# A change to a kernel

A Trainium2 kernel in raw Bass. Each change is traced through the code before it is run; then its result is given, and at the end why.

## The inputs

From the reference program:

~~~python
kernel_name = 'mk_vit_tower_cls_d4_tok_img768_r4_af86bf'
~~~

The reference program's inputs, by name, type and shape:

~~~text
x: float32 [64, 64, 64, 3]
cls_tok: float32 [1, 1, 192]
L0_tok_W: float32 [768, 192]
L0_tok_b: float32 [192]
L0_tok_pos_emb: float32 [16, 192]
L0_attn_qkv_w: float32 [576, 192]
L0_attn_qkv_b: float32 [576]
L0_attn_proj_w: float32 [192, 192]
L0_attn_proj_b: float32 [192]
L0_attn_q_norm_w: float32 [16]
L0_attn_k_norm_w: float32 [16]
L0_ffn_norm1_w: float32 [192]
L0_ffn_w_qkv: float32 [192, 1152]
L0_ffn_w_out: float32 [768, 192]
L0_ffn_norm2_w: float32 [192]
L0_ffn_w_router: float32 [192, 16]
L0_ffn_w_gate_up: float32 [16, 192, 768]
L0_ffn_w_down: float32 [16, 384, 192]
L1_attn_A_real: float32 [192, 64]
L1_attn_A_imag: float32 [192, 64]
L1_attn_B_mat: float32 [192, 64]
L1_attn_C_mat: float32 [192, 64]
L1_attn_log_delta: float32 [192]
L1_ffn_w1: float32 [768, 192]
L1_ffn_b1: float32 [768]
L1_ffn_alpha_w1: float32 [768]
L1_ffn_alpha_a1: float32 [192]
L1_ffn_w2: float32 [192, 768]
L1_ffn_b2: float32 [192]
L1_ffn_alpha_w2: float32 [192]
L1_ffn_alpha_a2: float32 [768]
L2_attn_qkv_w: float32 [576, 192]
L2_attn_qkv_b: float32 [576]
L2_attn_qkv_B: float32 [576, 192]
L2_attn_proj_w: float32 [192, 192]
L2_attn_proj_b: float32 [192]
L2_attn_proj_B: float32 [192, 192]
L2_ffn_moe0_W1: float32 [192, 768]
L2_ffn_moe0_b1: float32 [768]
L2_ffn_moe0_W2: float32 [768, 192]
L2_ffn_moe0_b2: float32 [192]
L2_ffn_A1_W: float32 [5, 192, 768]
L2_ffn_A1_b: float32 [5, 768]
L2_ffn_A2_W: float32 [5, 768, 192]
L2_ffn_A2_b: float32 [5, 192]
L2_ffn_G_W: float32 [6, 192, 2]
L2_ffn_mids: int32 [64]
L3_attn_sp_w: float32 [16, 192]
L3_attn_sp_b: float32 [16]
L3_attn_in_w: float32 [576, 192]
L3_attn_in_b: float32 [576]
L3_attn_out_w: float32 [192, 192]
L3_attn_out_b: float32 [192]
L3_attn_qw: float32 []
L3_ffn_Wg: float32 [192, 4]
L3_ffn_bg: float32 [4]
L3_ffn_W1: float32 [4, 192, 768]
L3_ffn_b1: float32 [4, 768]
L3_ffn_W2: float32 [4, 768, 192]
L3_ffn_b2: float32 [4, 192]
~~~

## The kernel

This version passes the check below. Parts that the changes do not touch are left out, as marked.

~~~python
from contextlib import ExitStack
import numpy as np
import concourse.bass as bass
from concourse import mybir
from concourse.alu_op_type import AluOpType as ALU
F32 = mybir.dt.float32
BF16 = mybir.dt.bfloat16
I32 = mybir.dt.int32
U32 = mybir.dt.uint32
ACT = mybir.ActivationFunctionType
AX_X = mybir.AxisListType.X
B = 64
NP = 16
N = NP + 1
# ... lines 15 to 23 left out
GI = 8
GPC = IC // GI
NG = B // GI
GW = GI * N
# ... lines 28 to 35 left out
KVH = 3
WD = 64
# ... lines 38 to 45 left out
MASKED = -1e30
# ... lines 47 to 49 left out
    def sb(self, name, shape, dt=F32):
        return self.ctx.enter_context(self.nc.sbuf_tensor(name, shape, dt))
# ... lines 52 to 78 left out
class Norm:
    def __init__(self, env, name, x, done, counts, var_banks=(1,) * NC, left=0):
        self.env, self.x, self.done, self.counts, self.var_banks = env, x, done, counts, list(var_banks)
# ... lines 82 to 99 left out
        nc, env = self.env.nc, self.env
# ... lines 101 to 103 left out
    def centre(self, dve, c):
        nc, env = self.env.nc, self.env
        dve.wait_ge(self.mean_ready, c + 1)
        nc.vector.tensor_tensor(chunk(self.x, c), chunk(env.h, c), env.ps[self.mean_bank][0:HD, None, 0:CW].broadcast_to([HD, 2, CW]),
                                ALU.subtract).then_inc(self.centred, 1)
    def square(self, act, c):
        nc, env = self.env.nc, self.env
# ... lines 111 to 115 left out
        nc, env = self.env.nc, self.env
# ... lines 117 to 124 left out
    def rstd(self, act, c):
        nc, env = self.env.nc, self.env
# ... lines 127 to 131 left out
        nc.scalar.activation(env.rs[:, c % 2], env.rs[:, c % 2], ACT.Exp, scale=-0.5).then_inc(self.rstd_ready, 1)
    def scale(self, dve, c):
        nc, env = self.env.nc, self.env
# ... lines 135 to 146 left out
        self.env, self.region, self.name, self.dram = env, region, name, dram
        self.allocate()
    def sb(self, n, shape, dt=F32):
        return self.region.enter_context(self.env.nc.sbuf_tensor(f"{self.name}_{n}", shape, dt))
# ... lines 151 to 166 left out
class WideWeights(Weights):
    def allocate(self):
        self.wq, self.wk = self.sb("wq", [HD, 2, QH * WD]), self.sb("wk", [HD, 2, KVH * 2 * WD])
        self.wv, self.wo = self.sb("wv", [HD, 2, KVH * WD]), self.sb("wo", [128, QH // 2, D])
# ... lines 171 to 226 left out
def complex_product(link, V, out_re, out_im, a_re, a_im, b_re, b_im, tmp):
    link(V.tensor_tensor(out_re, a_re, b_re, ALU.mult))
    link(V.tensor_tensor(tmp, a_im, b_im, ALU.mult))
    link(V.tensor_tensor(out_re, out_re, tmp, ALU.subtract))
# ... lines 231 to 233 left out
class Response:
    def __init__(self, env, region, dram):
        nc = env.nc
        def sb(n, shape):
            return region.enter_context(nc.sbuf_tensor("response_" + n, shape, F32))
        self.env, self.prm_dram, self.steps = env, dram["prm"], 0
# ... lines 240 to 246 left out
    def on_scalar(self, act):
        nc, d, t = self.env.nc, self.d, self.t
        act.wait_ge(self.dve_step, 2)
        nc.scalar.activation(d[:, :, 1], d[:, :, 0], ACT.Exp, scale=-1.0).then_inc(self.act_step, 1)
# ... lines 251 to 253 left out
        nc.scalar.activation(t[:, 0], t[:, 0], ACT.Exp).then_inc(self.act_step, 1)
# ... lines 255 to 257 left out
    def on_vector(self, dve):
# ... lines 259 to 268 left out
        link(V.tensor_scalar(d[:, :, 4], d[:, :, 2], 1.0, None, ALU.subtract))
        link(V.tensor_tensor(d[:, :, 4], d[:, :, 1], d[:, :, 4], ALU.subtract))
# ... lines 271 to 282 left out
        link(V.tensor_scalar(t[:, 2], t[:, 2], ROUND, None, ALU.subtract))
# ... lines 284 to 288 left out
        link(V.tensor_tensor(t[:, 4], t[:, 4], t[:, 5], ALU.subtract))
# ... lines 290 to 298 left out
    def first_taps(self):
# ... lines 300 to 306 left out
        link(V.tensor_scalar(t[:, 1], abr, 1.0, None, ALU.subtract))
# ... lines 308 to 312 left out
    def first_power(self):
# ... lines 314 to 317 left out
        link(V.tensor_tensor(y[:, :, 1], y[:, :, 1], t[:, 5], ALU.subtract))
# ... lines 319 to 323 left out
    def next_power(self, i):
        V, link, t, tw, sq = self.env.nc.vector, self.link, self.t, self.tw, self.sq
        link(V.tensor_tensor(t[:, 1], tw[:, i], tw[:, i], ALU.mult))
        link(V.tensor_tensor(t[:, 1], t[:, 1], sq[:, i], ALU.subtract))
        link(V.tensor_tensor(tw[:, i + 1], t[:, 1], sq[:, i], ALU.subtract))
        link(V.tensor_tensor(sq[:, i + 1], sq[:, i], sq[:, i], ALU.mult))
        self.power_ready.append(self.dve_steps)
    def on_pool(self, pool, part):
# ... lines 332 to 336 left out
        for i, at, n in (((0, 2, 1), (0, 3, 1), (1, 4, 2), (1, 6, 2)), ((2, 8, 4), (2, 12, 4), (3, 16, 1)))[part]:
# ... lines 338 to 342 left out
            step(V.tensor_tensor(y[:, :, at:at + n], y[:, :, at:at + n], z[:, :, 0:n], ALU.subtract))
        if part == 1:
            pool.sem_inc(self.ready, 1)
    def sum_up(self, dve):
        dve.wait_ge(self.ready, 1)
        self.env.nc.vector.reduce_sum(self.env.taps[:], self.y[:], AX_X)
def stage_tokens(env, patches, w, pos, response, ahead=()):
# ... lines 350 to 440 left out
def stage_narrow_attention(env, name, weights, rms=False, quantum=False, response=None, ahead=(), before=None, left=0, first_rms=None, router=None):
    nc = env.nc
    x, ps = env.x, env.ps
    HP = HN + 1 if quantum else HN
    keys_on_vector = rms or quantum
    with ExitStack() as ctx:
        def sb(n, shape, dt=F32):
            return ctx.enter_context(nc.sbuf_tensor(name + "_" + n, shape, dt))
# ... lines 449 to 455 left out
        vt = sb("vt", [HH * N, 2, GI, 2, HD])
        p = sb("p", [128, 2, 2, HP * N])
        pt = sb("pt", [HH * N, 2, 4, 128])
        mx = sb("mx", [128, 2, 2, HP])
        sm = sb("sm", [128, 2, 2, HP])
# ... lines 461 to 487 left out
        FV = GI // 2 + (1 if quantum else 0)
        scored, vt_ready, vt_evicted = sem("scored"), sem("vt_ready"), sem("vt_evicted")
        maxed, shifted, expd, summed, inverted = (sem(n) for n in ("maxed", "shifted", "expd", "summed", "inverted"))
# ... lines 491 to 506 left out
        def _(pe):
# ... lines 508 to 545 left out
            def scores(g):
# ... lines 547 to 549 left out
                if g >= 1:
                    pe.wait_ge(shifted, g)
                for i in range(GI):
                    i16 = (g % GPC) * GI + i
# ... lines 554 to 561 left out
                for i in range(GI if quantum else 0):
                    i16 = (g % GPC) * GI + i
# ... lines 564 to 568 left out
            def turn_values(g):
# ... lines 570 to 574 left out
                for f in range(GI // 2):
# ... lines 576 to 578 left out
                    for i in range(2):
                        for a in range(2):
                            o = (2 * i + a) * HD
                            last = nc.tensor.transpose(ps[5 + n % 2][0:HH * N, o:o + HD],
                                                       vx[:, c % 2, a, (g % GPC) * GI + 2 * f + i, :], env.ident[0:HD, 0:HD])
                    last.then_inc(vt_ready, 1)
                if quantum:
                    n = g * FV + FV - 1
                    pe.wait_ge(vt_evicted, n - 1)
                    for f in range(2):
                        for a in range(2):
                            o = (g * GI + 4 * f) * N
# ... lines 591 to 593 left out
            def turn_weights(g):
                pe.wait_ge(expd, g + 1)
# ... lines 596 to 605 left out
            def weigh(g):
# ... lines 607 to 612 left out
                for i in range(GI):
# ... lines 614 to 749 left out
        def _(act):
# ... lines 751 to 775 left out
            def take_norms(n):
# ... lines 777 to 780 left out
                fn, arg = ((ACT.Ln, {"bias": tiny[:, 0:1]}), (ACT.Exp, {"scale": 0.5}),
                           (ACT.Ln, {"bias": tiny[:, 1:2]}), (ACT.Exp, {"scale": -1.0}))[n]
# ... lines 783 to 789 left out
            def head_rms(t):
# ... lines 791 to 795 left out
                nc.scalar.activation(rrs[:, t % 2], rrs[:, t % 2], ACT.Exp, scale=-0.5).then_inc(head_rstd, 1)
            def take_values(g):
                for f in range(GI // 2):
# ... lines 799 to 811 left out
            def exponent(g):
                act.wait_ge(shifted, g + 1)
                nc.scalar.activation(p[:, g % 2], p[:, g % 2], ACT.Exp, scale=HW ** -0.5).then_inc(expd, 1)
# ... lines 815 to 837 left out
            if quantum:
                act.wait_ge(gate_in, 16)
                nc.scalar.activation(gate[:, 0:1], gate[:, 0:1], ACT.Exp, scale=-1.0).then_inc(gate_step, 1)
# ... lines 841 to 929 left out
        def _(dve):
# ... lines 931 to 953 left out
            def shift(g):
                s = ps[4][:, 0:2 * HN * N].rearrange("p (f h k) -> p f h k", f=2, k=N)
                pg = p[:, g % 2].rearrange("p f (h k) -> p f h k", k=N)
                dve.wait_ge(scored, g + 1)
                if g >= 2:
                    dve.wait_ge(pt_ready, g - 1)
                if quantum:
                    dve.wait_ge(ov_squared, g + 1)
                    V.tensor_tensor(pg[:, :, HN], osq[:, g % 2, :, 0], osq[:, g % 2, :, 1], ALU.add).then_inc(fid_ready, 1)
                V.reduce_max(mx[:, g % 2, :, 0:HN], s, AX_X).then_inc(maxed, 1)
                if quantum:
                    dve.wait_ge(fid_ready, g + 1)
                    V.reduce_max(mx[:, g % 2, :, HN], pg[:, :, HN], AX_X).then_inc(maxed, 1)
                    dve.wait_ge(maxed, 2 * g + 2)
                    V.tensor_tensor(pg[:, :, HN], pg[:, :, HN], mx[:, g % 2, :, HN, None].broadcast_to([128, 2, N]), ALU.subtract)
                else:
                    dve.wait_ge(maxed, g + 1)
                V.tensor_tensor(pg[:, :, 0:HN], s, mx[:, g % 2, :, 0:HN, None].broadcast_to([128, 2, HN, N]), ALU.subtract)\
                    .then_inc(shifted, 1)
            def total(g):
                pg = p[:, g % 2].rearrange("p f (h k) -> p f h k", k=N)
                dve.wait_ge(expd, g + 1)
                V.reduce_sum(sm[:, g % 2], pg, AX_X).then_inc(summed, 1)
                dve.wait_ge(summed, g + 1)
                V.reciprocal(sm[:, g % 2], sm[:, g % 2]).then_inc(inverted, 1)
                dve.wait_ge(inverted, g + 1)
                if quantum:
                    if g >= 2:
                        dve.wait_ge(qt_ready, g // GPC)
                    for f in range(2):
                        V.scalar_tensor_tensor(px[:, g % 2, f], p[:, g % 2, f, None, HN * N:HP * N].broadcast_to([128, 4, N]),
                                               sm[:, g % 2, f, HN:HP], gated_mask[:, :, None].broadcast_to([128, 4, N]),
                                               ALU.mult, ALU.mult).then_inc(spread, 1)
            def scale_context(g):
# ... lines 988 to 990 left out
                V.tensor_tensor(ct[:, g % 2].rearrange("p f (h d) -> p f h d", d=HW),
                                ps[1][:, 0:2 * D].rearrange("p (f h d) -> p f h d", f=2, d=HW),
                                sm[:, g % 2, :, 0:HN, None].broadcast_to([128, 2, HN, HW]), ALU.mult).then_inc(ct_scaled, 1)
# ... lines 994 to 1026 left out
            for c in range(NC):
# ... lines 1028 to 1030 left out
                if c == 0:
                    shift(0)
                if c >= 1:
                    ln.centre(dve, c - 1)
                shift(2 * c + 1)
# ... lines 1036 to 1043 left out
                if c >= 1:
                    ln.scale(dve, c - 1)
                if not more and first_rms is not None:
                    first_rms.scale(dve, 0)
                scale_context(2 * c + 1)
                if not more and first_rms is not None:
                    first_rms.scale(dve, 1)
                if rms and more:
                    head_scale(c + 1, 2)
                    head_scale(c + 1, 3)
                if more:
                    spread_values(c + 1)
                    shift(2 * c + 2)
                for m in range(2):
                    dve.wait_ge(o_proj, 2 * c + m + 1)
                    hc = chunk(env.h, c)[:, m]
                    V.scalar_tensor_tensor(hc, ps[1 - m][0:HD, 0:CW], ob[:, m:m + 1], hc,
                                           ALU.add, ALU.add).then_inc(added, 1)
            if not left:
                ln.centre(dve, L)
                ln.scale(dve, L)
        return ln
class Rms:
    def __init__(self, env, name, src, dst, w, bank, ready_src=None, per_chunk=1, early=False):
        self.bank = env.ps[bank]
        new_sem = env.handed_sem if early else env.sem
        self.env, self.src, self.dst, self.w, self.ready_src, self.per_chunk = env, src, dst, w, ready_src, per_chunk
        self.squared = new_sem(name + "_squared")
        self.mean_ready = new_sem(name + "_mean_ready")
        self.log_mean = new_sem(name + "_log_mean")
        self.factor_ready = new_sem(name + "_factor_ready")
        self.ready = new_sem(name + "_ready")
    def square(self, act, c):
        nc, env = self.env.nc, self.env
        if self.ready_src is not None:
            act.wait_ge(self.ready_src, self.per_chunk * (c + 1))
        if c >= 2:
            act.wait_ge(self.mean_ready, c - 1)
        nc.scalar.activation(self.sq[:, c % 2], chunk(self.src, c), ACT.Square).then_inc(self.squared, 1)
    def mean(self, pe, c):
        nc, env = self.env.nc, self.env
        pe.wait_ge(self.squared, c + 1)
        if c > 0:
            pe.wait_ge(self.log_mean, c)
        for a in range(2):
            last = nc.tensor.matmul(self.bank[0:HD, 0:CW], env.mean_w, self.sq[:, c % 2, a], start=a == 0, stop=a == 1)
        last.then_inc(self.mean_ready, 1)
    def factor(self, act, c):
        nc, env = self.env.nc, self.env
        act.wait_ge(self.mean_ready, c + 1)
        if c >= 2:
            act.wait_ge(self.ready, 2 * (c - 1))
        nc.scalar.activation(self.rs[:, c % 2], self.bank[0:HD, 0:CW], ACT.Ln, bias=env.rms_eps[0:HD, :]).then_inc(self.log_mean, 1)
        act.wait_ge(self.log_mean, c + 1)
        nc.scalar.activation(self.rs[:, c % 2], self.rs[:, c % 2], ACT.Exp, scale=-0.5).then_inc(self.factor_ready, 1)
    def scale(self, dve, c):
        nc = self.env.nc
        dve.wait_ge(self.factor_ready, c + 1)
        for a in range(2):
            nc.vector.scalar_tensor_tensor(chunk(self.dst, c)[:, a], chunk(self.src, c)[:, a], self.w[0:HD, a:a + 1],
                                           self.rs[:, c % 2], ALU.mult, ALU.mult).then_inc(self.ready, 1)
def stage_wide_attention(env, name, weights, n1, before, router, ahead=()):
    nc = env.nc
    x, x2, ps = env.x, env.x2, env.ps
    JQ = QH // 2
    R = JQ * N
    KC = KVH * N
    KS = KVH * SLOT
    TQK = JQ + KVH
    NT = TQK + 2
    RB = 4
    with ExitStack() as ctx:
        def sb(n, shape, dt=F32):
            return ctx.enter_context(nc.sbuf_tensor(name + "_" + n, shape, dt))
        def sem(n):
            return env.sem(name + "_" + n)
        wq, wk, wv, wo, w_in = weights.wq, weights.wk, weights.wv, weights.wo, weights.w_in
        raw = sb("raw", [128, RB, CW])
        swp = sb("swapped", [128, RB, CW])
        q = sb("q", [128, 2, IC, R])
# ... lines 1124 to 1130 stand in the diff
        pt = sb("pt", [KS, 2, 2, GI, R])
        cx = sb("cx", [128, 2, JQ, CW])
        rsq2, rrs2 = sb("rsq2", [HD, 2, 2, CW]), sb("rrs2", [HD, 2, CW])
        added = sem("added")
        L = NC - 1
        n1.bank, n1.ready_src = ps[0], before.ready
        before.mean_bank = before.var_banks[L] = 1
        n2 = Rms(env, name + "_n2", x, x2, cols(env, "n2w"), 1, added, 2)
        n2.sq, n2.rs = rsq2, rrs2
        zeroed, projected, taken, swapped, sin_done, cos_done, turned = (
            sem(n) for n in ("zeroed", "projected", "taken", "swapped", "sin_done", "cos_done", "turned"))
        scored, masked, maxed, shifted, expd, summed, inverted, normed = (
            sem(n) for n in ("scored", "masked", "maxed", "shifted", "expd", "summed", "inverted", "normed"))
        filled, moved, out_ready, h_added = (sem(n) for n in ("filled", "moved", "out_ready", "h_added"))
        FG = 1 + 6
        FC = GPC * FG
        def fill_of(g, j):
            base = FC * (g // GPC)
            return base + g % GPC if j == 0 else base + GPC + (FG - 1) * (g % GPC) + j - 1
        block = ctx.enter_context(nc.Block())
        @block.sync
        def _(sp):
            for w in ahead:
                w.load(sp)
        @block.tensor
        def _(pe):
            def project(c, t):
                if t == 0:
                    pe.wait_ge(n1.ready, 2 * (c + 1))
                if t >= 2:
                    pe.wait_ge(taken, NT * c + t - 1)
                    if c == 0 and t - 2 < TQK:
                        pe.wait_ge(cos_done, t - 1)
                elif c == 1:
                    pe.wait_ge(taken, NT)
                elif c >= 2:
                    pe.wait_ge(added, 2 * (c - 2) + t + 1)
                if t < TQK:
                    w, at, rows = (wq, 128 * t, 128) if t < JQ else (wk, 128 * (t - JQ), 128)
                else:
                    w, at, rows = (wv, 0, 2 * WD) if t == TQK else (wv, 2 * WD, WD)
                for a in range(2):
                    last = nc.tensor.matmul(ps[2 + t % 2][0:rows, 0:CW], w[:, a, at:at + rows],
                                            chunk(x2, c)[:, a], start=a == 0, stop=a == 1)
                last.then_inc(projected, 1)
            def scores(g):
                c = g // GPC
                pe.wait_ge(turned, TQK * (c + 1))
                if g >= 1:
                    pe.wait_ge(masked, g)
                for i in range(GI):
                    i16 = (g % GPC) * GI + i
                    for e in range(2):
                        last = nc.tensor.matmul(ps[4 + e][0:R, i * KC:(i + 1) * KC], q[e * WD:(e + 1) * WD, c % 2, i16, :],
                                                k[e * WD:(e + 1) * WD, c % 2, :, i16 * N:(i16 + 1) * N], start=True, stop=True)
                last.then_inc(scored, 1)
            def bank(g, j):
                n = fill_of(g, j)
                if n >= 2:
                    pe.wait_ge(moved, n - 1)
                return ps[6 + n % 2]
            def turn_values(g):
                c = g // GPC
                pe.wait_ge(taken, NT * (c + 1))
                to = bank(g, 0)
                for i in range(GI):
                    last = nc.tensor.transpose(to[0:KS, i * WD:(i + 1) * WD],
                                               vs[:, c % 2, (g % GPC) * GI + i].rearrange("p g k -> p (g k)"), env.ident[0:WD, 0:WD])
                last.then_inc(filled, 1)
            def weigh(g, u):
                if u == 0:
                    pe.wait_ge(normed, g + 1)
                if u < 4:
                    to, e = bank(g, 1 + u), u % 2
                    for i in range(4):
                        last = nc.tensor.transpose(to[0:KS, i * R:(i + 1) * R],
                                                   p[:, g % 2, e, 4 * (u // 2) + i].rearrange("p g k -> p (g k)"), env.ident[0:R, 0:R])
                else:
                    j = u - 4
                    pe.wait_ge(moved, fill_of(g, 2 + 2 * j) + 1)
                    to = bank(g, 1 + u)
                    for i in range(4):
                        for e in range(2):
                            last = nc.tensor.matmul(to[e * WD:(e + 1) * WD, i * R:(i + 1) * R], vt[:, g % 2, 4 * j + i, :],
                                                    pt[:, g % 2, e, 4 * j + i, :], start=True, stop=True)
                last.then_inc(filled, 1)
            def project_out(c, parts):
                pe.wait_ge(moved, fill_of(GPC * c + GPC - 1, 6) + 1)
                for m in parts:
                    if c + 1 < NC:
                        pe.wait_ge(taken, NT * (c + 2))
                    else:
                        pe.wait_ge(added, 2 * (c - 1) + m + 1)
                    for j in range(JQ):
                        last = nc.tensor.matmul(ps[2 + m][0:HD, 0:CW], wo[:, j, m * HD:(m + 1) * HD], cx[:, c % 2, j],
                                                start=j == 0, stop=j == JQ - 1)
                    last.then_inc(out_ready, 1)
            pe.wait_ge(w_in, 64)
            for t in range(NT):
                project(0, t)
                if t == 1:
                    before.mean(pe, L)
                if t == 4:
                    before.var(pe, L)
                if t >= 1:
                    env.idle_products(1, 6, 256)
            scores(0)
            turn_values(0)
            for c in range(NC):
                more = c + 1 < NC
                if more:
                    project(c + 1, 0)
                else:
                    env.idle_products(1, 0)
                scores(2 * c + 1)
                turn_values(2 * c + 1)
                if c >= 1:
                    n2.mean(pe, c - 1)
                if not more:
                    env.idle_products(3, 0)
                if more:
                    project(c + 1, 1)
                if c + 2 < NC:
                    n1.mean(pe, c + 2)
                for u in range(6):
                    weigh(2 * c, u)
                    if more:
                        project(c + 1, 2 + u)
                if not more:
                    pe.wait_ge(router.small_in, 16)
                    pe.wait_ge(n2.ready, 2 * c)
                    env.route_early(pe, router, x2, 0, 0, EARLY)
                for u in range(6):
                    weigh(2 * c + 1, u)
                    if more and 8 + u < NT:
                        project(c + 1, 8 + u)
                project_out(c, (0,))
                if more:
                    scores(2 * c + 2)
                    turn_values(2 * c + 2)
                project_out(c, (1,))
            env.idle_products(1, 6)
            n2.mean(pe, NC - 1)
            env.idle_products(3, 6)
        @block.scalar
        def _(act):
            def take(c, t):
                n = NT * c + t
                act.wait_ge(projected, n + 1)
                if t < TQK:
                    r = TQK * c + t
                    if r >= RB:
                        act.wait_ge(turned, r - RB + 1)
                    nc.scalar.activation(raw[:, r % RB], ps[2 + t % 2][:, 0:CW], ACT.Copy).then_inc(taken, 1)
                else:
                    if c >= 2 and t == TQK:
                        act.wait_ge(filled, fill_of(GPC * (c - 2) + GPC - 1, 0) + 1)
                    for v in range(2 if t == TQK else 1):
                        last = nc.scalar.activation(vs[:, c % 2, :, 2 * (t - TQK) + v, 0:N],
                                                    ps[2 + t % 2][v * WD:(v + 1) * WD, 0:CW].rearrange("p (i k) -> p i k", k=N), ACT.Copy)
                    last.then_inc(taken, 1)
            def take_values(g):
                n = fill_of(g, 0)
                act.wait_ge(filled, n + 1)
                if g >= 2:
                    act.wait_ge(filled, fill_of(g - 2, 6) + 1)
# ... lines 1297 to 1303 stand in the diff
                if u < 4:
                    nc.scalar.activation(pt[:, g % 2, u % 2, 4 * (u // 2):4 * (u // 2) + 4].rearrange("p i r -> p (i r)"),
                                         ps[6 + n % 2][0:KS, 0:4 * R], ACT.Copy).then_inc(moved, 1)
                else:
                    if c >= 2:
                        act.wait_ge(out_ready, 2 * (c - 1))
                    o = ((g % GPC) * GI + 4 * (u - 4)) * N
                    nc.scalar.activation(cx[:, c % 2, :, o:o + 4 * N].rearrange("p j (i n) -> p i j n", n=N),
                                         ps[6 + n % 2][:, 0:4 * R].rearrange("p (i j n) -> p i j n", i=4, j=JQ), ACT.Copy).then_inc(moved, 1)
            act.preload_act_table_set("natural_log_exp_and_others")
            for t in range(NT):
                if t == TQK:
                    act.wait_ge(zeroed, 1)
                take(0, t)
                if t == 3:
                    before.square(act, L)
                if t == 5:
                    before.rstd(act, L)
            for c in range(NC):
                more = c + 1 < NC
                take_values(2 * c)
                exponent(2 * c)
                if c >= 1:
                    n2.square(act, c - 1)
                if more:
                    take(c + 1, 0)
                take_values(2 * c + 1)
                if c + 2 < NC:
                    n1.square(act, c + 2)
                if c >= 1:
                    n2.factor(act, c - 1)
                if more:
                    take(c + 1, 1)
                if c + 2 < NC:
                    n1.factor(act, c + 2)
                for u in range(6):
                    move_weighed(2 * c, u)
                    if more:
                        take(c + 1, 2 + u)
                    if u == 2:
                        exponent(2 * c + 1)
                for u in range(6):
                    move_weighed(2 * c + 1, u)
                    if more and 8 + u < NT:
                        take(c + 1, 8 + u)
            n2.square(act, NC - 1)
            n2.factor(act, NC - 1)
        @block.gpsimd
        def _(pool):
            pool.memset(vs[:, :, :, :, N:], 0.0).then_inc(zeroed, 1)
            def table(tab):
                return tab[:, None, :].broadcast_to([128, IC, N])
            def by_token(ap):
                return ap.rearrange("p (i n) -> p i n", n=N)
            def turn(c):
                for t in range(TQK):
                    r = TQK * c + t
                    pool.wait_ge(swapped, r + 1)
                    if c > 0:
                        nc.gpsimd.tensor_tensor(by_token(raw[:, r % RB]), by_token(raw[:, r % RB]), table(env.cos), ALU.mult).then_inc(cos_done, 1)
                    nc.gpsimd.tensor_tensor(by_token(swp[:, r % RB]), by_token(swp[:, r % RB]), table(env.sin), ALU.mult).then_inc(sin_done, 1)
            turn(0)
            pool.memset(p[:], 0.0).then_inc(zeroed, 1)
            for c in range(NC):
                if c + 1 < NC:
                    turn(c + 1)
                pool.wait_ge(added, 2 * c + 2)
                nc.gpsimd.tensor_tensor(chunk(env.h, c), chunk(env.h, c), chunk(x, c), ALU.add).then_inc(h_added, 1)
            pool.wait_ge(h_added, NC)
        @block.vector
        def _(dve):
            def swap(c, t):
                r = TQK * c + t
                dve.wait_ge(taken, NT * c + t + 1)
                nc.vector.stream_shuffle(swp[:, r % RB], raw[:, r % RB], [i ^ 1 for i in range(32)]).then_inc(swapped, 1)
                if c == 0:
                    dve.wait_ge(swapped, r + 1)
                    nc.vector.tensor_tensor(raw[:, r % RB].rearrange("p (i n) -> p i n", n=N),
                                            ps[2 + t % 2][:, 0:CW].rearrange("p (i n) -> p i n", n=N),
                                            env.cos[:, None, :].broadcast_to([128, IC, N]), ALU.mult).then_inc(cos_done, 1)
            def turn(c, t):
                r = TQK * c + t
                dve.wait_ge(cos_done, r + 1)
                dve.wait_ge(sin_done, r + 1)
                if c >= 2 and t == 0:
                    dve.wait_ge(scored, GPC * (c - 1))
                if t < JQ:
                    nc.vector.tensor_tensor(q[:, c % 2, :, t * N:(t + 1) * N], raw[:, r % RB].rearrange("p (i n) -> p i n", n=N),
                                            swp[:, r % RB].rearrange("p (i n) -> p i n", n=N), ALU.add).then_inc(turned, 1)
                else:
# ... lines 1394 to 1417 stand in the diff
                swap(0, t)
                if t >= 1:
                    turn(0, t - 1)
                if t == 2:
                    before.centre(dve, L)
                if t == 6:
                    before.scale(dve, L)
            turn(0, TQK - 1)
            dve.wait_ge(zeroed, 2)
# ... lines 1427 to 1436 stand in the diff
                if c >= 1:
                    n2.scale(dve, c - 1)
                if more:
                    swap(c + 1, 2)
                    turn(c + 1, 1)
                normalise(2 * c + 1)
                if more:
                    for t in range(3, TQK):
                        swap(c + 1, t)
                        turn(c + 1, t - 1)
                    turn(c + 1, TQK - 1)
                if c + 2 < NC:
                    n1.scale(dve, c + 2)
                for m in range(2):
                    if m == 1 and more:
                        shift(2 * c + 2)
                    dve.wait_ge(out_ready, 2 * c + m + 1)
                    xc = chunk(x, c)[:, m]
                    nc.vector.tensor_tensor(xc, ps[2 + m][0:HD, 0:CW], xc, ALU.add).then_inc(added, 1)
            n2.scale(dve, NC - 1)
            dve.wait_ge(n2.ready, 2 * NC)
def stage_routed_ffn(env, name, router, experts, src, E, K, TL, norm_out, load_experts=False, out=None):
    nc = env.nc
    ps = env.ps
    top2 = K == 2
    RT = 128
    NR = -(-T // RT)
    LAST = T - (NR - 1) * RT
    FN = EF if top2 else FF
    NH = FN // 128
    BW = 384
    HF = FN // BW
    KU = [HD if top2 else HD + 1, HD]
    assert TL * RT >= T * K + E * (RT - 1) - RT + 1 and TL % 2 == 0
    with ExitStack() as ctx:
        def sb(n, shape, dt=F32):
            return ctx.enter_context(nc.sbuf_tensor(name + "_" + n, shape, dt))
        def sem(n):
            return env.sem(name + "_" + n)
        wr, wu, wd = router.wr, experts.wu, experts.wd
        chosen = sb("chosen", [RT, NR, E])
        lg, pr, t1, t2 = (sb(n, [RT, NR, E]) for n in ("lg", "pr", "t1", "t2"))
        picked, place = sb("picked", [RT, K, NR, E]), sb("place", [RT, K, NR, E])
        before = sb("before", [RT, NR + 1, E])
        r0, r2 = sb("r0", [RT, NR]), sb("r2", [RT, K, NR])
        cnt = sb("cnt", [RT, 4, E])
        tile_cmp, tile_sum, tile_expert = sb("tile_cmp", [1, TL, E]), sb("tile_sum", [1, TL]), sb("tile_expert", [1, TL], I32)
        WIDTH = D if top2 else 2 * D
        LISTS = 2 if top2 else 1
        xtok = sb("xtok", [RT, K, NR, WIDTH])
        xs = sb("xs", [RT, 2, WIDTH])
        back, taken = sb("back", [RT, TL], U32), sb("taken", [RT, TL], U32)
        number, in_tile, lane = (sb(n, [RT, K, NR]) for n in ("number", "in_tile", "lane"))
        xf = sb("xf", [KU[0], 2, 2, RT])
        hid = sb("hid", [RT, 2, FN])
        hidt = sb("hidt", [128, 2, NH, RT])
        ys = sb("ys", [RT, 2, D])
        yb = [xtok[:, k, :, 0:D] for k in range(K)]
        if top2:
            share = sb("share", [RT, 2, NR])
            top8, at8, at = sb("top8", [RT, NR, 8]), sb("at8", [RT, NR, 8], U32), sb("at", [RT, K, NR])
            gs = sb("gs", [RT, 2, BW])
            part, weight = sb("part", [RT, TL]), sb("weight", [RT, K, NR])
            second = sb("second", [RT, TL])
            spare = xtok[:, 1].rearrange("p t d -> p (t d)")
            listed = spare[:, 0:K * NR * LISTS * TL].rearrange("p (k t l i) -> p k t l i", k=K, t=NR, l=LISTS)
            here = spare[:, K * NR * LISTS * TL:K * NR * (LISTS + 1) * TL].rearrange("p (k t i) -> p k t i", k=K, t=NR)
            at_lane = experts.wd[:, E - 4:E].rearrange("p e j d -> p (e j d)").rearrange("p (k t r) -> p k t r", k=K, t=NR)
        else:
            bg, b2 = router.bg, router.b2
            rest = sb("rest", [RT, TL, D])
            listed, here, at_lane = sb("listed", [RT, K, NR, LISTS, TL]), sb("here", [RT, K, NR, TL]), sb("at_lane", [RT, K, NR, RT])
        x_rows, y_rows, AT = env.x_rows[name], env.y_rows if top2 else out, TL * RT
        small_in, w_in = router.small_in, experts.w_in
        routed, exp_in, exp_out, chain = (sem(n) for n in ("routed", "logits_shifted", "logits_exp", "router_steps"))
        zeroed, prefix_ready, rank_ready, lanes_ready, tiles_ready = (
            sem(n) for n in ("zeroed", "prefix_ready", "rank_ready", "lanes_ready", "tiles_ready"))
        xt_ready, xt_moved, rows_out = sem("xt_ready"), sem("xt_moved"), sem("rows_out")
        early_read = sem("early_read")
        lists_ready, taken_ready, listed_read = sem("lists_ready"), sem("taken_ready"), sem("listed_read")
# ... lines 1517 to 1522 left out
        out_turned, added, ones_ready, summed = sem("out_turned"), sem("added"), sem("ones_ready"), sem("summed")
# ... lines 1524 to 1569 left out
        def _(pe):
# ... lines 1571 to 1647 left out
            def turn_out(t):
                pe.wait_ge(summed, t // 2 + 1)
# ... lines 1650 to 1689 left out
        def _(act):
# ... lines 1691 to 1706 left out
            if top2:
                act.wait_ge(exp_in, 1)
                nc.scalar.activation(pr[:], pr[:], ACT.Exp).then_inc(exp_out, 1)
# ... lines 1710 to 1780 left out
        def _(dve):
# ... lines 1782 to 1804 left out
            link(V.reduce_max(r0[:], lg[:], AX_X))
            valid = env.valid[:, :, None].broadcast_to([RT, NR, E])
            if top2:
                V.tensor_tensor(pr[:], lg[:], over(r0), ALU.subtract).then_inc(exp_in, 1)
                dve.wait_ge(exp_out, 1)
                link(V.reduce_sum(r0[:], pr[:], AX_X))
# ... lines 1811 to 1842 left out
            link(V.tensor_scalar(cnt[:, 0], cnt[:, 0], ROUND, ROUND, ALU.add, ALU.subtract))
            link(V.tensor_tensor_scan(cnt[:, 1], env.ones[:, 0:E], cnt[:, 0], 0.0, ALU.mult, ALU.add))
            upto = cnt[:, 1]
            link(V.tensor_tensor(cnt[:, 3], upto, cnt[:, 0], ALU.subtract))
# ... lines 1847 to 1851 left out
            link(V.reduce_sum(r2[:], place[:], AX_X))
            link(V.tensor_scalar(in_tile[:], r2[:], 1.0 / RT, 0.5 / RT - 0.5, ALU.mult, ALU.add))
            link(V.tensor_scalar(in_tile[:], in_tile[:], ROUND, ROUND, ALU.add, ALU.subtract))
# ... lines 1855 to 1871 left out
            link(V.reduce_sum(tile_sum[:], tile_cmp[:], AX_X))
# ... lines 1873 to 1921 left out
            def sum_rows(b):
# ... lines 1923 to 1925 left out
                V.tensor_tensor(both[0], both[0], both[1], ALU.add).then_inc(summed, 1)
# ... lines 1927 to 1951 left out
def stage_convolution(env, name, quant, before, ahead=()):
# ... lines 1953 to 1958 left out
    with ExitStack() as ctx:
        def sb(n, shape, dt=F32):
            return ctx.enter_context(nc.sbuf_tensor(name + "_" + n, shape, dt))
# ... lines 1962 to 2075 left out
        def _(dve):
# ... lines 2077 to 2098 left out
            def quantise(i):
# ... lines 2100 to 2102 left out
                V.tensor_scalar(r[:], w[:], ROUND, ROUND, ALU.add, ALU.subtract).then_inc(rounded, 1)
# ... lines 2104 to 2115 left out
            V.reduce_sum(mean2[:], quant.m2r[:], AX_X)
            link(V.reduce_sum(mean1[:], quant.m1r[:], AX_X))
# ... lines 2118 to 2141 left out
def stage_quantised_ffn(env, name, weights):
# ... lines 2143 to 2146 left out
    with ExitStack() as ctx:
        def sb(n, shape, dt=F32):
            return ctx.enter_context(nc.sbuf_tensor(name + "_" + n, shape, dt))
# ... lines 2150 to 2237 left out
        def _(dve):
            V = nc.vector
            def quant_x(c):
# ... lines 2241 to 2245 left out
                V.tensor_scalar(xq[:, c % 2], xt[:, c % 2], ROUND, ROUND, ALU.add, ALU.subtract).then_inc(x_step, 1)
            def quant_g(c, half):
# ... lines 2248 to 2256 left out
                V.tensor_scalar(gq[:, c % 2, part], gc, ROUND, None, ALU.subtract).then_inc(g_step, 1)
# ... lines 2258 to 2282 left out
def stage_class_ffn(env, name, weights, before, ahead=()):
# ... lines 2284 to 2293 left out
        def sb(n, shape, dt=F32):
            return ctx.enter_context(nc.sbuf_tensor(name + "_" + n, shape, dt))
# ... lines 2296 to 2311 left out
        before.var_banks[L] = 1
# ... lines 2313 to 2480 left out
def constants():
# ... lines 2482 to 2489 left out
    d = np.arange(WD)
    inv = (1.0 / np.float32(THETA) ** (np.arange(0, WD, 2, dtype=np.float32) / np.float32(WD))).astype(np.float32)
# ... lines 2492 to 2494 left out
    causal = np.full((128, KVH * N), MASKED, np.float32)
# ... lines 2496 to 2498 left out
    causal[:len(r)][seen] = 0.0
# ... lines 2500 to 2514 left out
    return [("earlier", earlier), ("valid", valid), ("lane_no", lane_no), ("tile_no", tile_no), ("row_no", row_no), ("slot_no", slot_no), ("expert_no", expert_no), ("same_tile", same_tile), ("same_expert", same_expert), ("ones", ones), ("image_mask", image_mask), ("conj", conj), ("slot_sum", slot_sum), ("cos", cos), ("sin", sin), ("causal", causal),
            ("mean_w", mean_w), ("head_mask", head_mask), ("head_mean", head_mean), ("ident", ident)]
def build(nc, d, out, con_at, con_n):
    ctx = ExitStack()
    with ctx:
        env = Env(nc, ctx)
        env.h = env.sb("h", [HD, 2, T])
        env.h4 = env.h[:, :, :].rearrange("p a (b n) -> p a b n", n=N)
        env.x = env.sb("x", [HD, 2, T])
        env.x2 = env.sb("x2", [HD, 2, T])
        env.taps = env.sb("taps", [HD, 2, N])
        env.sq = env.sb("ln_sq", [HD, 2, 2, CW])
        env.rs = env.sb("ln_rs", [HD, 2, CW])
        env.ln_eps = env.sb("ln_eps", [128, 1])
        env.rms_eps = env.sb("rms_eps", [128, 1])
        env.vec = env.sb("vec", [128, d["vec"].shape[1]])
        env.vec_dram = d["vec"]
        env.vec_in = env.keep_sem("vec_in")
        env.con = env.sb("con", [128, con_n])
        env.con_dram = d["con"]
        env.con_in = env.keep_sem("con_in")
# ... lines 2536 to 2538 left out
        env.mean_w, env.head_mask, env.head_mean, env.ident = con("mean_w", HD), con("head_mask", HD), con("head_mean", HD), con("ident", 128)
        env.ones, env.image_mask, env.conj = con("ones", 128), con("image_mask", 128), con("conj", 128)
        env.slot_sum = con("slot_sum", 128)
        env.earlier, env.valid, env.tile_no = con("earlier", 128), con("valid", 128), con("tile_no", 128)
        env.row_no, env.slot_no, env.expert_no = con("row_no", 128), con("slot_no", 128), con("expert_no", 128)
        env.lane_no = con("lane_no", 128)
        env.same_tile, env.same_expert = con("same_tile", 128), con("same_expert", 128)
        env.x_rows = {"moe": nc.dram_tensor("moe_x_rows", (1 + T, D), F32).ap(),
                      "f3": nc.dram_tensor("f3_x_rows", (1 + T, 2 * D), F32).ap()}
        env.y_rows = nc.dram_tensor("y_rows", (MOE_TILES * 128 + 2 * T, D), F32).ap()
        env.row_zero = env.keep_sem("row_zero")
        env.cos, env.sin, env.causal = con("cos", 128), con("sin", 128), con("causal", QH // 2 * N)
        env.psall = ctx.enter_context(nc.psum_tensor("banks", [128, 8, 512], F32))
        env.ps = [env.psall[:, i, :] for i in range(8)]
# ... lines 2553 to 2593 left out
def prepare(inp):
# ... lines 2595 to 2603 left out
    a["g0_wq"] = halves(w[:, 0:QH * WD])
    wk = w[:, QH * WD:(QH + KVH) * WD].reshape(D, KVH, 1, WD)
    a["g0_wk"] = halves(np.broadcast_to(wk, (D, KVH, 2, WD)).reshape(D, KVH * 2 * WD))
    a["g0_wv"] = halves(w[:, (QH + KVH) * WD:])
# ... lines 2608 to 2662 left out
~~~

## The check

Each version is built for the chip and then run in the instruction-level simulator with its race detector on. The run must end, and the outputs must be finite and agree with the reference within bounds. A version can fail by a data race, a semaphore race, a deadlock, NaN or inf, wrong values, a read of memory that it has not written, or a refusal by the build. The simulator fills memory that was never written with NaN and refuses most reads of bytes that still belong to an earlier tile. The race detector takes semaphore waits and drains, with what follows from them, as order. Queue order serves between TensorE's matmuls and transposes, except in the row-tile case below; on another engine it does not order a compute instruction's write after an earlier compute instruction's read, whatever the distance. It also counts as data races, when nothing orders them, two engines on one PSUM bank and 32-partition quadrant, reads included; two matmuls from different row tiles of one tiling mode into one bank and quadrant; and two Pool instructions in which different Q7 cores both read or both write the same 16 partitions, the cores being counted from each operand's start partition. A wait on an engine's compute instruction covers its earlier compute instructions. Most reads of SBUF or PSUM bytes last written under another tensor's name are refused, padding included.

## Change 1, to the kernel above

~~~diff
--- before.py
+++ after.py
@@ -1124,7 +1124,7 @@
         k = sb("k", [128, 2, KVH, CW])
         vs = sb("vs", [WD, 2, IC, KVH, SLOT])
         vt = sb("vt", [KS, 2, GI, WD])
-        s = sb("s", [R, 2, GI, KC])
+        s = sb("s", [R, 2, 2, GI, KC])
         mx = sb("mx", [R, 2, GI])
         sm = sb("sm", [R, 2, GI])
         p = sb("p", [R, 2, 2, GI, KVH, SLOT])
@@ -1297,7 +1297,7 @@
                 nc.scalar.activation(vt[:, g % 2].rearrange("p i d -> p (i d)"), ps[6 + n % 2][0:KS, 0:GI * WD], ACT.Copy).then_inc(moved, 1)
             def exponent(g):
                 act.wait_ge(shifted, g + 1)
-                nc.scalar.activation(s[:], s[:], ACT.Exp, scale=WD ** -0.5).then_inc(expd, 1)
+                nc.scalar.activation(s[:, g % 2], s[:, g % 2], ACT.Exp, scale=WD ** -0.5).then_inc(expd, 1)
             def move_weighed(g, u):
                 c, n = g // GPC, fill_of(g, 1 + u)
                 act.wait_ge(filled, n + 1)
@@ -1394,24 +1394,24 @@
                     nc.vector.tensor_tensor(k[:, c % 2, t - JQ], raw[:, r % RB], swp[:, r % RB], ALU.add).then_inc(turned, 1)
             def shift(g):
                 sc = env.psall[0:R, 4:6, 0:GI * KC].rearrange("p e (i k) -> p e i k", k=KC)
-                if g >= 1:
-                    dve.wait_ge(normed, g)
+                if g >= 2:
+                    dve.wait_ge(normed, g - 1)
                 dve.wait_ge(scored, g + 1)
-                nc.vector.tensor_tensor(s[:], sc, env.causal[:, None, None, :].broadcast_to([R, 2, GI, KC]), ALU.add).then_inc(masked, 1)
+                nc.vector.tensor_tensor(s[:, g % 2], sc, env.causal[:, None, None, :].broadcast_to([R, 2, GI, KC]), ALU.add).then_inc(masked, 1)
                 dve.wait_ge(masked, g + 1)
-                nc.vector.reduce_max(mx[:], s[:], AX_X).then_inc(maxed, 1)
+                nc.vector.reduce_max(mx[:], s[:, g % 2], AX_X).then_inc(maxed, 1)
                 dve.wait_ge(maxed, g + 1)
-                nc.vector.tensor_tensor(s[:], s[:], mx[:, :, :, None].broadcast_to([R, 2, GI, KC]), ALU.subtract).then_inc(shifted, 1)
+                nc.vector.tensor_tensor(s[:, g % 2], s[:, g % 2], mx[:, :, :, None].broadcast_to([R, 2, GI, KC]), ALU.subtract).then_inc(shifted, 1)
             def normalise(g):
                 dve.wait_ge(expd, g + 1)
-                nc.vector.reduce_sum(sm[:], s[:], AX_X).then_inc(summed, 1)
+                nc.vector.reduce_sum(sm[:], s[:, g % 2], AX_X).then_inc(summed, 1)
                 dve.wait_ge(summed, g + 1)
                 nc.vector.reciprocal(sm[:], sm[:]).then_inc(inverted, 1)
                 dve.wait_ge(inverted, g + 1)
                 if g >= 2:
                     dve.wait_ge(filled, fill_of(g - 2, 4) + 1)
                 for e in range(2):
-                    last = nc.vector.tensor_tensor(p[:, g % 2, e, :, :, 0:N], s[:, e].rearrange("p i (g k) -> p i g k", k=N),
+                    last = nc.vector.tensor_tensor(p[:, g % 2, e, :, :, 0:N], s[:, g % 2, e].rearrange("p i (g k) -> p i g k", k=N),
                                                    sm[:, e, :, None, None].broadcast_to([R, GI, KVH, N]), ALU.mult)
                 last.then_inc(normed, 1)
             for t in range(TQK):
@@ -1427,10 +1427,10 @@
             shift(0)
             for c in range(NC):
                 more = c + 1 < NC
+                shift(2 * c + 1)
                 normalise(2 * c)
                 if more:
                     swap(c + 1, 0)
-                shift(2 * c + 1)
                 if more:
                     swap(c + 1, 1)
                     turn(c + 1, 0)
~~~

### Trace

1. The diff, hunk by hunk.
 - `s` grows from `[R, 2, GI, KC]` to `[R, 2, 2, GI, KC]`, a second slot; `mx` and `sm` stay single.
 - `exponent(g)` works in place on `s[:, g % 2]`.
 - `shift(g)` waits `normed >= g - 1` for g >= 2 (formerly `normed >= g` for g >= 1) and uses slot g % 2. It still reads PSUM banks 4 and 5.
 - `normalise(g)` reads `s[:, g % 2]`; `sm` is shared.
 - In the Vector loop, `shift(2 * c + 1)` moves ahead of `normalise(2 * c)` and `swap(c + 1, 0)`.

2. Shapes. GI = 8 and KC = 3 * 17 = 51. The view of `at_lane` needs 4 * NH * D = 2 * 9 * 128, and the 1152 = (QH + 2 * 3) * 64 columns of `L0_ffn_w_qkv` give JQ = 6, TQK = 9, NT = 11, R = 102. `s[:, g % 2]` is `[102, 2, 8, 51]`, the same shape as the old `s[:]`, with the same dense inner steps. The `normalise` operand `s[:, g % 2, e]` drops two dims and leaves `p i (g k)`, which the rearrange splits as before. Partition starts are unchanged, so each operand remains as legal as it was.

3. Space. The growth is 2 * 8 * 51 * 4 = 3264 bytes per partition. The resident weights depend on values in left-out lines, so the total cannot be formed. The growth is small.

4. Could the second slot of `s` be overwritten early? The writer is `nc.vector.tensor_tensor(s[:, g % 2], sc, ...)`. Its predecessor in the slot is trip g - 2, whose last reader is the product in `normalise(g - 2)`.
 - g = 0 and 1: fresh slots, fully written by the mask add before `reduce_max`.
 - g = 2: waits `normed >= 1`, which the last product of `normalise(0)` raises.
 - g = 3: waits `normed >= 2`, raised by `normalise(1)`.
 - g = 7: waits `normed >= 6`, raised by `normalise(5)`.
 The increment sits on the `e = 1` product, and a wait on it covers the `e = 0` product too. ACT's in-place Exp for trip g - 2 lies before that, through `expd`. Both slots are held correctly.

5. Does ACT touch a slot that Vector is writing? `exponent(2c)` waits `shifted >= 2c + 1` and uses slot 0. Meanwhile `shift(2c + 1)` writes slot 1. `exponent(2c + 1)` waits `shifted >= 2c + 2`, the subtract of that slot. `normalise(2c)` waits `expd >= 2c + 1`. All increments of `shifted` are on Vector and all of `expd` on ACT, in order, so running one trip ahead makes no threshold ambiguous.

6. `mx` is single while two shifts can now run without a normalise between. Can `reduce_max` of `shift(1)` overwrite `mx` while the subtract of `shift(0)` still reads it? Queue order is not enough on Vector: to the race detector it does not order a compute instruction's write after an earlier compute instruction's read. Between them stands `dve.wait_ge(masked, 2)`, on the mask add that follows the subtract on Vector. A wait on an engine's compute instruction covers its earlier compute instructions, so the subtract is finished. The same holds for every g.

7. `sm` is the more delicate one. For `normalise(2c)`, c >= 1, the prior readers are the products of `normalise(2c - 1)`. The waits `masked >= 2c + 2` and `maxed >= 2c + 2` inside `shift(2c + 1)` name instructions issued after those products, which settles it.
 For `normalise(2c + 1)`, the prior readers are the products of `normalise(2c)`. The wait `expd >= 2c + 2` once implied them through `shifted`, because the shift came after. Now `shift(2c + 1)` precedes them, so that chain is gone. Is another left?
 - ACT issues `exponent(2 * c + 1)` only after `move_weighed(2c, 0..2)`.
 - Each of those waits `act.wait_ge(filled, n + 1)` for `fill_of(2c, 1..3)`.
 - PE's `weigh(2c, 0)` begins with `pe.wait_ge(normed, g + 1)`, that is 2c + 1, raised by the last product.
 So products, `normed`, `filled`, ACT's wait and `expd` form a chain of waits. With c = 0: `normed` 1, fill 2 (`filled >= 3`), then `expd` 2. The last trip, c = 3, has no `take` or `swap`, but `if u == 2` is unconditional. The chain stands.

8. Deadlock: Vector now needs `scored >= 2c + 2` before it performs `normalise(2c)`. What does PE need first?
 - c = 0: `scores(0)`, `turn_values(0)`, `project(1, 0)` (needs `taken >= 11`, the first chunk's takes, and `n1.ready >= 4`), then `scores(1)`, which waits `masked >= 1` from `shift(0)` and `turned >= 9`. All exist before the Vector loop or come from the earlier stage.
 - c = 1: `project(2, 0)` waits `added >= 1` and `n1.ready >= 6`, raised in Vector's trip 0; `scores(3)` waits `masked >= 3`, raised by `shift(2)` in trip 0, and `turned >= 18`, also trip 0. Before that, `project_out(0, (1,))` needs `taken >= 22` and the moves of trip 0, whose `normalise` calls are done.
 - c = 3: `idle_products(1, 0)` and `scores(7)`, which waits `masked >= 7` from `shift(6)`.
 Nothing before `scores(2c + 1)` needs `normed >= 2c + 1`. No cycle forms.

9. Does ACT block something needed by the moved shift? ACT's `exponent(2c)` needs only `shift(2c)`. Its `move_weighed(2c, u)` waits for PE `weigh`, which waits for `normalise(2c)`, now after `shift(2c + 1)`; that shift needs no ACT work of this trip. `take(c + 1, 0)` still precedes `swap(c + 1, 0)`, merely later. The raw ring is guarded by `turned >= r - 3`, unchanged.

10. Banks 4 and 5: `scores(2c + 2)` waits `masked >= 2c + 2`, raised by the mask add of the moved shift, the only read of those banks. No PE write meets the read. `p` slots keep `filled >= fill_of(g - 2, 4) + 1`, and `q`/`k` slots keep their `scored` wait; `turn(c + 1, ...)` still follows the shift.

11. Weighing: the slots, the single `mx`, the single `sm`, the bank reuse and the wait cycle all close. The riskiest new access is `reduce_sum(sm[:], ...)` in `normalise(2c + 1)`, closed by `pe.wait_ge(normed, g + 1)` in `weigh` followed by ACT's `filled` wait ahead of `exponent(2 * c + 1)`. The unseen space total leaves a small doubt. The forecast is a pass.

Verdict before the run: it passes the check (chance of passing: 92 in 100).

### Result

The version passed the check.

## Why change 1 passed

A near version deadlocked:

~~~text
DeadlockException: Deadlock detected!
simulate(): machine quiescent with 18 timeline(s) still parked — deadlock:
  core 0 I-1917: parked on SemWait { wait: SyncWait { sync_type: semaphore, id: 137, ant_name: Some("g0_normed"), wait_mode: sem_ge_imm, wait_value: Some(1), wait_reg: None }, receive_overhead_ns: 12 }
  core 0 I-2673: parked on SemWait { wait: SyncWait { sync_type: semaphore, id: 138, ant_name: Some("g0_filled"), wait_mode: sem_ge_imm, wait_value: Some(3), wait_reg: None }, receive_overhead_ns: 8 }
[cut]
~~~

From that version to this one:

~~~diff
--- before.py
+++ after.py
@@ -1395,6 +1395,6 @@
             def shift(g):
                 sc = env.psall[0:R, 4:6, 0:GI * KC].rearrange("p e (i k) -> p e i k", k=KC)
-                if g >= 1:
-                    dve.wait_ge(normed, g)
+                if g >= 2:
+                    dve.wait_ge(normed, g - 1)
                 dve.wait_ge(scored, g + 1)
                 nc.vector.tensor_tensor(s[:, g % 2], sc, env.causal[:, None, None, :].broadcast_to([R, 2, GI, KC]), ALU.add).then_inc(masked, 1)
~~~

The place most easily broken is the guard on the `s` slot in `shift`, because `shift(2 * c + 1)` now stands ahead of `normalise(2 * c)` on Vector. The guard reads `if g >= 2: dve.wait_ge(normed, g - 1)`. `shift(1)` takes the fresh slot 1 and waits for no `normed`; `shift(3)` waits for 2, already raised by `normalise(1)`. The last reader of the slot, `normalise(g - 2)`, is therefore finished and lies earlier in Vector's program.

The near version kept `dve.wait_ge(normed, g)` for `g >= 1`. There `shift(1)` waits for `normed >= 1`, whose only source is `normalise(0)`, later on the same engine. Vector blocks itself. The message fits: I-1917 is parked on `g0_normed` at 1, and is either that Vector wait or PE's in `weigh(0, 0)`; it does not say which. I-2673, parked on `g0_filled` at 3, is likely ACT's `move_weighed(0, 0)`, since `fill_of(0, 1)` is 2 and the wait is `n + 1`.

The single `sm` is held by another chain: `pe.wait_ge(normed, g + 1)` in `weigh`, then ACT's `filled` waits before `exponent(2 * c + 1)`. The rule, from the code: an in-order engine cannot wait for an increment that it issues only later.

On a chip. No chip run of this version is shown, and a pass in the simulator leaves that open.

The trace in hindsight. The forecast was right. Steps 4 and 8 decided it: step 4 gives the new thresholds (1 for g = 2, 6 for g = 7), and step 8 shows that nothing ahead of `scores(2c + 1)` needs `normed >= 2c + 1`. Step 7 found the less obvious `sm` chain, and its counts recompute. Step 2 takes JQ = 4 as fitting: `if t == 6` shows only that TQK is at least 7 if that branch is to run, and QH is on a left-out line, so R = 68, `turned >= 7` and step 8's 9, 14 and 18 rest on a guess that no closure needs. Step 3 could not form the space total; the build that passed settles it.

To carry over. When a second buffer slot lets a producing step move ahead of the step that frees the old slot on the same engine, check that its reuse wait is lowered by one trip. Then recheck the single scratch tiles for the order that the old wait supplied.
